# A change to a kernel

A Trainium2 kernel in raw Bass. Each change is traced through the code before it is run; then its result is given, and at the end why.

## The inputs

From the reference program:

~~~python
kernel_name = 'mk_conv_preact_d2_conv_nchw256_51a3bc'
~~~

The reference program's inputs, by name, type and shape:

~~~text
x: float32 [8, 256, 28, 28]
L0_conv_w_p1: float32 [18, 256, 3, 3]
L0_conv_b_p1: float32 [18]
L0_conv_w_m1: float32 [9, 256, 3, 3]
L0_conv_b_m1: float32 [9]
L0_conv_w_c1: float32 [1024, 256, 3, 3]
L0_conv_w_p2: float32 [18, 1024, 3, 3]
L0_conv_b_p2: float32 [18]
L0_conv_w_m2: float32 [9, 1024, 3, 3]
L0_conv_b_m2: float32 [9]
L0_conv_w_c2: float32 [256, 1024, 3, 3]
L1_conv_Wq: float32 [256, 256]
L1_conv_Wk: float32 [256, 256]
L1_conv_Wv: float32 [256, 256]
L1_conv_Wout: float32 [256, 768]
L1_conv_bout: float32 [256]
~~~

## The kernel

This version passes the check below. Parts that the changes do not touch are left out, as marked.

~~~python
from contextlib import ExitStack
import numpy as np
import concourse.bass as bass
from concourse import mybir
ALU = mybir.AluOpType
ACT = mybir.ActivationFunctionType
F32 = mybir.dt.float32
F16 = mybir.dt.float16
I32 = mybir.dt.int32
AX = mybir.AxisListType
ABSMAX = bass.bass_isa.ReduceOp.absmax
B, C, HID, S = 8, 256, 1024, 28
PIX = S * S
TAPS = 9
OFF = 3 * TAPS
RB = 4
BP = RB * S
NB = S // RB
JW = TAPS * BP
# ... lines 20 to 24 left out
HALF = PIX // 2
FAR = 2.999
GN_EPS = 1e-5
HEADS, HD = 8, 32
WINDOWS = (1, 2, 4)
VW = 2 * HD + 1
Q_UP, S_DOWN, V_UP, O_UP = 2.0 ** 15, 2.0 ** -20, 2.0 ** 8, 2.0 ** 10
NORM_EPS = 1e-6 * Q_UP * Q_UP * S_DOWN * V_UP
W_SLOTS, W_SLOT = 18, 1024
# ... lines 34 to 40 left out
def constants():
# ... lines 42 to 53 left out
    masks = np.zeros((BP, len(WINDOWS), 2 * NB - 1, RB, S), np.float16)
# ... lines 55 to 66 left out
def since(count):
    return count + START
# ... lines 69 to 78 left out
def three_passes(pe, out, lhs, rhs, start, stop):
    for i, (a, b) in enumerate(LO_HI):
        mm = pe.matmul(out, lhs(a), rhs(b), start=start and i == 0, stop=stop and i == 2,
# ... lines 82 to 130 left out
def offset_conv_pe(pe, ps, w, xp, tiles):
    steps = [(kt, n, a, b) for kt in range(tiles) for n in range(TAPS) for a, b in LO_HI]
    for half in range(2):
        for i, (kt, n, a, b) in enumerate(steps):
            g = i % 4
            top = n // 3 + half * (S // 2)
            mm = pe.matmul(ps[32 * g:32 * g + 32, half, 0:HALF], w(kt, n, a),
# ... lines 138 to 173 left out
    to = to.rearrange("r (k q) -> k r q", q=BP)
# ... lines 175 to 201 left out
        def sb(name, shape, dt=F32):
            return ctx.enter_context(nc.sbuf_tensor(name, shape, dt))
# ... lines 204 to 216 left out
class Weights:
# ... lines 218 to 241 left out
    def split_low(self, dve, inv, k):
        for c in range(W_SLOTS):
            dve.wait_ge(k.s_whi, since(c + 1))
            dve.scalar_tensor_tensor(self.half(c, 1), self.words(c + 1), inv, self.half(c, 0),
                                     ALU.mult, ALU.subtract).then_inc(k.s_wlo, 1)
def largest_weight_pool(pool, maxes, most, k):
    pool.wait_ge(k.s_wmax, since(W_SLOTS + 1))
    pool.partition_all_reduce(most[:], maxes[:, W_SLOTS:W_SLOTS + 1], 128, ABSMAX
                              ).then_inc(k.s_wmax, 1)
def offset_weights_dve(dve, wo32, wo, maxes2, most2, osc, kept, k, p, m, extra=None):
# ... lines 252 to 261 left out
    dve.scalar_tensor_tensor(osc[:, 1:2], kept.rows[:, 1:2], kept.scale_of(m, OFF), osc[:, 0:1],
                             ALU.mult, ALU.add).then_inc(k.s_osc, 1)
    dve.wait_ge(k.s_osc, since(2))
    if extra is not None:
        dve.tensor_scalar(osc[:, 1:2], osc[:, 1:2], extra, None, ALU.mult).then_inc(k.s_osc, 1)
    dve.wait_ge(k.s_wohi, since(2))
    for a, z, name in ((0, 2 * TAPS, p), (2 * TAPS, OFF, m)):
        dve.scalar_tensor_tensor(wo[:, 1, :, a:z], wo32[:, :, a:z], kept.inv_of(name),
                                 wo[:, 0, :, a:z], ALU.mult, ALU.subtract).then_inc(k.s_wolo, 1)
def offset_weights_pool(pool, maxes2, most2, k):
    pool.wait_ge(k.s_womax, since(2))
    pool.partition_all_reduce(most2[:], maxes2[:], 128, ABSMAX).then_inc(k.s_womax, 1)
# ... lines 274 to 282 left out
def stage_norm(nc, kept, wts, x, w1, woff1, boff1, consts, xT_d, pos_d):
    with ExitStack() as c:
        def sb(name, shape, dt=F32):
            return c.enter_context(nc.sbuf_tensor("n_" + name, shape, dt))
# ... lines 287 to 296 left out
        maxes, most = sb("maxes", [128, W_SLOTS + 1]), sb("most", [128, 1])
# ... lines 298 to 316 left out
        block = stage_block(nc, c)
        @block.sync
        def _(sp):
            for t, name in ((kept.grp, "grp"), (kept.ident, "ident"), (kept.sel, "sel"),
                            (kept.negq, "negq"), (kept.rows, "rows"), (p0n, "p0n")):
                sp.dma_start(t[:], consts[name]).then_inc(k.s_const, 16)
            sp.dma_start(bo[:], boff1).then_inc(k.s_const, 16)
            sp.dma_start(wo32[:], woff1).then_inc(k.s_wo, 16)
            for b in range(B):
                sp.dma_start(xs[:, :, b, :], x[b].rearrange("(k p) i j -> p k (i j)", p=128)
                             ).then_inc(s_img[b], 16)
            wts.load(sp, w1, k)
            with sp.Fori(0, B) as b:
                sp.wait_ge(k.s_xthi, since(len(TWOS) * (b + 1)))
                sp.wait_ge(k.s_xtlo, since(len(TWOS) * (b + 1)))
                sp.dma_start(xT_d[b], xt[:].rearrange("p t h c -> p (t h c)")).then_inc(k.s_xtout, 16)
                store_positions_sp(sp, b, pos_d[b], pos, msk, k)
            sp.wait_ge(k.s_xtout, since(16 * B))
            sp.wait_ge(k.s_posout, since(32 * B))
        @block.gpsimd
        def _(pool):
            pool.memset(wo[:], 0.0).then_inc(k.s_zero, 1)
            pool.memset(xp[:], 0.0).then_inc(k.s_zero, 1)
            pool.memset(reach[:], 0.0).then_inc(k.s_zero, 1)
            offset_weights_pool(pool, maxes2, most2, k)
            far_flag_pool(pool, reach, k)
            largest_weight_pool(pool, maxes, most, k)
        @block.vector
        def _(dve):
            dve.wait_ge(k.s_const, since(16 * 7))
# ... lines 347 to 349 left out
            with dve.Fori(0, B) as b:
# ... lines 351 to 366 left out
                for i, ts in enumerate(TWOS):
                    dve.wait_ge(k.s_xthi, since(len(TWOS) * b + i + 1))
                    dve.tensor_tensor(xt[:, ts, 1, :], two(psT, i, ts), xt[:, ts, 0, :],
                                      ALU.subtract).then_inc(k.s_xtlo, 1)
# ... lines 371 to 373 left out
            dve.wait_ge(k.s_wmax, since(W_SLOTS + 2))
# ... lines 375 to 377 left out
        def _(act):
            offset_weights_act(act, wo32, wo, kept, k, "p1", "m1")
            gn_statistics_act(act, gn, k)
            act.wait_ge(k.s_zero, since(3))
            act.wait_ge(k.s_const, since(16 * 7))
            act.wait_ge(k.s_osc, since(2))
            with act.Fori(0, B) as b:
                act.wait_ge(k.s_conv, since(b))
                for ct in range(CT):
                    act.wait_ge(k.s_xn, since(CT * b + ct + 1))
                    act.activation(xp[:, ct, 0, 1:1 + S, 1:1 + S],
                                   xn[:, ct, :].rearrange("p (i j) -> p i j", j=S), ACT.Copy
                                   ).then_inc(k.s_xphi, 1)
                act.wait_ge(k.s_xtout, since(16 * b))
                for i, ts in enumerate(TWOS):
                    act.wait_ge(k.s_tr, since(len(TWOS) * b + i + 1))
                    act.activation(xt[:, ts, 0, :], two(psT, i, ts), ACT.Copy).then_inc(k.s_xthi, 1)
                offsets_act(act, b, psA, psB, quarters, osc[:, 1:2], bo, offs, msk, k)
            wts.split_high(act, kept.inv_of("w1"), k)
        @block.tensor
        def _(pe):
            pe.wait_ge(k.s_const, since(16 * 7))
            gn_statistics_pe(pe, kept.grp, gn, k)
            pe.wait_ge(k.s_wolo, since(2))
            with pe.Fori(0, B) as b:
                pe.wait_ge(k.s_xn, since(CT * (b + 1)))
                pe.wait_ge(k.s_xtlo, since(len(TWOS) * b))
                for t in range(NB):
                    for ct in range(CT):
                        mm = pe.transpose(psT[:, t // 2, (t % 2) * C + ct * 128:
                                              (t % 2) * C + (ct + 1) * 128],
                                          xn[:, ct, t * BP:(t + 1) * BP], kept.ident[:])
                    if t % 2 or t == NB - 1:
                        mm.then_inc(k.s_tr, 1)
                pe.wait_ge(k.s_xplo, since(CT * (b + 1)))
                pe.wait_ge(k.s_quarters, since(2 * b))
                offset_conv_pe(pe, psA, lambda kt, n, h: wo[:, h, kt * TAPS + n, :],
                               lambda kt, h: xp[:, kt, h], CT).then_inc(k.s_conv, 1)
                sum_quarters_pe(pe, b, psB, kept.sel, quarters, k)
# ... lines 417 to 428 left out
def earlier(b, n, slots, per_image):
    return per_image * b + max(0, n - slots + 1)
def wait_both(sp, first, second):
    for _, count in (first, second):
# ... lines 433 to 436 left out
class Sampler:
    def __init__(self, nc, c, stage, kept, plan, pos_slots, g_at, g_free):
        def sb(name, shape, dt=F32):
            return c.enter_context(nc.sbuf_tensor(f"{stage}_{name}", shape, dt))
# ... lines 441 to 456 left out
    def load(self, sp, b, n, pos_d):
# ... lines 458 to 460 left out
        wait_both(sp, (k.s_col, earlier(b, n, 2, L)), (k.s_drow, rows_used))
# ... lines 462 to 466 left out
    def landed(self, eng, sems, b, m):
        L, slots = len(self.plan.loads), len(sems)
        in_slot = len(range(m % slots, L, slots))
        eng.wait_ge(sems[m % slots], since(16 * (in_slot * b + m // slots + 1)))
# ... lines 471 to 496 left out
    def dve(self, dve, b, upto):
# ... lines 498 to 500 left out
        for n in range(start, upto):
            t, m = p.pairs[n][1], p.load_of[n]
            if p.first[m] == n:
# ... lines 504 to 507 left out
                dve.tensor_tensor(self.col[:, m % self.slots, :], self.dcol[:],
                                  self.cm[:, m % 2, 1, :], ALU.mult).then_inc(k.s_col, 1)
# ... lines 510 to 523 left out
        (hi, shape), (lo, _) = self.g_at(n, 0), self.g_at(n, 1)
# ... lines 525 to 535 left out
def stage_layer1(nc, kept, wts, xT_d, pos_d, h_d):
    with ExitStack() as c:
        def sb(name, shape, dt=F32):
            return c.enter_context(nc.sbuf_tensor("l_" + name, shape, dt))
# ... lines 540 to 557 left out
        smp = Sampler(nc, c, "l", kept, None, 2, g_at, None)
        smp.g_free = lambda act, b, n: act.wait_ge(k.s_pair, since(earlier(b, n, GS, len(smp.plan.pairs))))
        block = stage_block(nc, c)
# ... lines 561 to 564 left out
        def sample_block(pe, b, plan, r):
            pairs = plan.of_unit(r)
            for n in pairs:
                pe.wait_ge(smp.k.s_glo, since(len(plan.pairs) * b + n + 1))
                t = plan.pairs[n][1]
                for ct in range(CT):
                    for h in range(2):
                        if n == pairs[0]:
                            pe.wait_ge(k.s_xolo, since(4 * NB * b + max(0, 4 * (r - 1) + 2 * ct + h + 1)))
                        mm = three_passes(pe, ps_x[:, 2 * ct + h, 0:JW // 2],
# ... lines 575 to 577 left out
                        if n == pairs[-1] and 2 * ct + h < 3:
                            mm.then_inc(k.s_xo, 1)
                mm.then_inc(k.s_pair, 1)
        @block.sync
        def _(sp):
            def store_h(b, i):
                sp.wait_ge(k.s_h, since(HT * (2 * b + i + 1)))
                for j, r in enumerate(GROUPS[i]):
                    sp.dma_start(h_d[b, r], hb[:, j].rearrange("p m q -> p (m q)")
                                 ).then_inc(k.s_hout, 16)
            def image(b, first):
                for r in range(NB):
                    if r == 2:
                        if not first:
                            store_h(b - 1, 1)
                        sp.wait_ge(k.s_pair, since(len(smp.plan.pairs) * b))
                        sp.dma_start(xt[:].rearrange("p t h c -> p (t h c)"), xT_d[b]
                                     ).then_inc(k.s_xtin, 16)
                    if r == GROUPS[1][0] + 1:
                        store_h(b, 0)
                    smp.load(sp, b, r, pos_d)
            def emit(band):
                start(band)
                image(0, True)
                with sp.Fori(1, B) as b:
                    image(b, False)
                store_h(B - 1, 1)
                sp.wait_ge(k.s_hout, since(16 * NB * B))
            both_bands(sp, kept, 0, emit)
        @block.scalar
        def _(act):
# ... lines 609 to 638 left out
        def _(dve):
# ... lines 640 to 667 left out
        def _(pe):
            def emit(band):
                start(band)
                plan = smp.plan
                with pe.Fori(0, B) as b:
                    pe.wait_ge(k.s_xtin, since(16 * (b + 1)))
                    for i, rs in enumerate(GROUPS):
                        for r in rs:
                            sample_block(pe, b, plan, r)
                        pe.wait_ge(k.s_xolo, since(4 * (NB * b + rs[-1] + 1)))
                        for m in range(HT):
                            pe.wait_ge(k.s_h, since(earlier(2 * b + i, m, 4, HT)))
                            for kt in range(CT * TAPS):
                                ct, n = divmod(kt, TAPS)
                                mm = three_passes(
                                    pe, ps_h[:, m % 4, 0:len(rs) * BP],
                                    lambda a: wts.half(kt, a)[:, m * 128:(m + 1) * 128],
                                    lambda a: xo[:, ct, a, 0:len(rs), n * BP:(n + 1) * BP],
                                    kt == 0, kt == CT * TAPS - 1)
                            mm.then_inc(k.s_conv, 1)
            both_bands(pe, kept, 0, emit)
def stage_offsets2(nc, kept, wts, w2, woff2, boff2, consts, h_d, pos_d):
    with ExitStack() as c:
        def sb(name, shape, dt=F32):
            return c.enter_context(nc.sbuf_tensor("o_" + name, shape, dt))
# ... lines 693 to 699 left out
        maxes, most = sb("maxes", [128, W_SLOTS + 1]), sb("most", [128, 1])
# ... lines 701 to 716 left out
        block = stage_block(nc, c)
# ... lines 718 to 734 left out
        def _(sp):
            sp.dma_start(p0n[:], consts["p0n"]).then_inc(k.s_const, 16)
            sp.dma_start(bo[:], boff2).then_inc(k.s_const, 16)
            sp.dma_start(wo32[:], woff2).then_inc(k.s_wo, 16)
            def load(bb, i):
                for n in range(NB * i, NB * (i + 1)):
                    sp.wait_ge(k.s_hplo, since(earlier(bb, n, HS, ROUND)))
                    sp.dma_start(hs[:, n % HS].rearrange("p m q -> p (m q)"),
                                 h_d[bb * 2 + i, n % NB]).then_inc(s_hin[n % HS], 16)
            by_image(sp, load, lambda b: store_positions_sp(sp, b, pos_d[b], pos, msk, k))
            wts.load(sp, w2, k)
            sp.wait_ge(k.s_posout, since(32 * B))
        @block.gpsimd
        def _(pool):
            pool.memset(wo[:], 0.0).then_inc(k.s_zero, 1)
            pool.partition_all_reduce(kept.hmax[:, 1:2], kept.hmax[:, 0:1], 128, ABSMAX
                                      ).then_inc(k.s_hall, 1)
            pool.memset(hp[:], 0.0).then_inc(k.s_zero, 1)
            pool.memset(reach[:], 0.0).then_inc(k.s_zero, 1)
            offset_weights_pool(pool, maxes2, most2, k)
            far_flag_pool(pool, reach, k)
            largest_weight_pool(pool, maxes, most, k)
        @block.vector
        def _(dve):
            dve.wait_ge(k.s_hall, since(1))
            power_of_two(dve, k.s_hscale, kept.hmax[:, 1:2], kept.scale_of("h"), kept.inv_of("h"))
            dve.wait_ge(k.s_const, since(16 * 2))
            offset_weights_dve(dve, wo32, wo, maxes2, most2, osc, kept, k, "p2", "m2",
                               kept.scale_of("h", OFF))
            dve.wait_ge(k.s_zero, since(3))
            def split(bb, i):
                for t in range(NB):
                    n = NB * i + t
                    dve.wait_ge(s_hin[n % HS], since(16 * (USES[n % HS] * bb + n // HS + 1)))
                    dve.tensor_scalar(hs[:, n % HS], hs[:, n % HS], kept.inv_of("h"), None,
                                      ALU.mult).then_inc(k.s_hs, 1)
                    dve.wait_ge(k.s_hphi, since(ROUND * bb + n + 1))
                    for m in range(HT):
                        ins = dve.tensor_tensor(inner(1, i, t)[:, m], as_rows(n % HS)[:, m],
                                                inner(0, i, t)[:, m], ALU.subtract)
                    ins.then_inc(k.s_hplo, 1)
            by_image(dve, split, lambda b: positions_dve(dve, b, offs, p0n, pos, reach, k))
            far_flag_dve(dve, reach, kept.rows, kept.far[:, 1:2], k)
            wts.largest(dve, maxes, k)
            dve.wait_ge(k.s_wmax, since(W_SLOTS + 2))
            power_of_two(dve, k.s_wscale, most[:], kept.scale_of("w2"), kept.inv_of("w2"))
            wts.split_low(dve, kept.inv_of("w2"), k)
        @block.scalar
        def _(act):
            offset_weights_act(act, wo32, wo, kept, k, "p2", "m2")
            act.wait_ge(k.s_zero, since(3))
            act.wait_ge(k.s_const, since(16 * 2))
            act.wait_ge(k.s_osc, since(3))
            def split(bb, i):
                if not (isinstance(bb, int) and bb == 0):
                    act.wait_ge(k.s_conv, since(2 * bb + i - 1))
                for t in range(NB):
                    n = NB * i + t
                    act.wait_ge(k.s_hs, since(ROUND * bb + n + 1))
                    for m in range(HT):
                        ins = act.activation(inner(0, i, t)[:, m], as_rows(n % HS)[:, m], ACT.Copy)
                    ins.then_inc(k.s_hphi, 1)
            by_image(act, split, lambda b: offsets_act(act, b, psA, psB, quarters, osc[:, 1:2], bo,
                                                       offs, msk, k))
            wts.split_high(act, kept.inv_of("w2"), k)
        @block.tensor
        def _(pe):
            pe.wait_ge(k.s_wolo, since(2))
            with pe.Fori(0, B // 2) as bb:
                for i in range(2):
                    b = 2 * bb + i
                    pe.wait_ge(k.s_hplo, since(NB * (b + 1)))
                    pe.wait_ge(k.s_quarters, since(2 * b))
                    offset_conv_pe(pe, psA, lambda kt, n, h: wo[:, h, kt * TAPS + n, :],
                                   lambda kt, h: hp[:, i, kt, h], HT).then_inc(k.s_conv, 1)
                    sum_quarters_pe(pe, b, psB, kept.sel, quarters, k)
def stage_layer2(nc, kept, wts, h_d, pos_d, x, x1_d):
    with ExitStack() as c:
        def sb(name, shape, dt=F32):
            return c.enter_context(nc.sbuf_tensor("m_" + name, shape, dt))
# ... lines 815 to 819 left out
        YS = 4
# ... lines 821 to 842 left out
        def g_at(n, h):
            u, _, r = smp.plan.pairs[n]
            at = (r - now["units"][u][1][0]) * BP
            return g[:, u % 2, h, :, at:at + BP], lambda v: v.rearrange("p (k q) -> p k q", q=BP)
        def g_free(act, b, n):
            u = smp.plan.pairs[n][0]
            act.wait_ge(k.s_unit, since(earlier(b, u, 2, len(now["units"]))))
        smp = Sampler(nc, c, "m", kept, None, 4, g_at, g_free)
        block = stage_block(nc, c)
# ... lines 852 to 854 left out
        def pieces(u):
            rs = now["units"][u][1]
# ... lines 857 to 863 left out
        def _(sp):
# ... lines 865 to 867 left out
            def emit(band):
                start(band)
                U = len(now["units"])
                def image(b, first):
                    done = 0
                    for u in range(U):
                        sp.wait_ge(k.s_hhlo, since(earlier(b, u, 2, U)))
# ... lines 875 to 892 left out
        def hin(eng, b, u, U):
            eng.wait_ge(s_hin[u % 2], since(16 * (len(range(u % 2, U, 2)) * b + u // 2 + 1)))
        def used(eng, b, y, U):
            n = y - YS
            if n < 0:
                eng.wait_ge(k.s_unit, since(U * b))
            elif n % NY == NY - 1:
                eng.wait_ge(k.s_unit, since(U * b + n // NY + 1))
            else:
                eng.wait_ge(k.s_out, since((NY - 1) * (U * b + n // NY) + n % NY + 1))
        @block.scalar
        def _(act):
            def emit(band):
                start(band)
                U = len(now["units"])
                def split(b, u):
                    hin(act, b, u, U)
                    act.wait_ge(k.s_y, since(NY * earlier(b, u, 2, U)))
                    act.activation(hh[:, u % 2, 0].rearrange("p m q -> p (m q)"), hs[:, u % 2],
                                   ACT.Copy, scale=kept.inv_of("h")).then_inc(k.s_hhhi, 1)
                with act.Fori(0, B) as b:
                    split(b, 0)
                    smp.act(act, b, smp.plan.of_unit(0)[-1] + 1)
                    for u in range(U):
                        ahead = smp.plan.of_unit(u + 1) if u + 1 < U else []
                        for j, (n0, nt) in enumerate(YC):
# ... lines 919 to 921 left out
                            act.activation(ys[:, y % YS, 0, 0:nt * C], ps_y[:, y % YS, 0:nt * C],
                                           ACT.Copy).then_inc(k.s_yhi, 1)
# ... lines 924 to 930 left out
        def _(dve):
# ... lines 932 to 934 left out
            def emit(band):
                start(band)
                U = len(now["units"])
                def split(b, u):
                    dve.wait_ge(k.s_hhhi, since(U * b + u + 1))
                    dve.scalar_tensor_tensor(hh[:, u % 2, 1].rearrange("p m q -> p (m q)"),
                                             hs[:, u % 2], kept.inv_of("h"),
                                             hh[:, u % 2, 0].rearrange("p m q -> p (m q)"),
                                             ALU.mult, ALU.subtract).then_inc(k.s_hhlo, 1)
                with dve.Fori(0, B) as b:
                    split(b, 0)
                    smp.dve(dve, b, smp.plan.of_unit(0)[-1] + 1)
                    for u in range(U):
                        ahead = smp.plan.of_unit(u + 1) if u + 1 < U else []
                        for j, (n0, nt) in enumerate(YC):
# ... lines 950 to 956 left out
                            if ahead and 1 <= j <= len(ahead):
                                smp.dve(dve, b, ahead[j - 1] + 1)
                    smp.dves = 0
                    dve.wait_ge(k.s_unit, since(U * (b + 1)))
                    dve.wait_ge(k.s_xin, since(16 * (b + 1)))
                    for mt in range(CT):
                        for i, grp in enumerate(GROUPS):
                            w = len(grp) * BP
                            into = xr[:, mt, grp[0] * BP:grp[0] * BP + w]
                            dve.scalar_tensor_tensor(into, ps_o[:, 2 * mt + i, 0:w], sw[:, 0:1],
                                                     into, ALU.mult, ALU.add).then_inc(k.s_fin, 1)
            both_bands(dve, kept, 1, emit)
        @block.tensor
        def _(pe):
            def emit(band):
                start(band)
                U = len(now["units"])
                def products(b, u, j):
# ... lines 975 to 978 left out
                    pe.wait_ge(k.s_ylo, since(earlier(b, y, YS, NY * U)))
                    for m in range(HT):
                        at = 4096 * j + m * nt * C
                        mm = three_passes(pe, ps_y[:, y % YS, 0:nt * C],
# ... lines 983 to 986 left out
                    mm.then_inc(k.s_y, 1)
                def sample(b, u, j, begun):
                    n0, nt = YC[j]
                    y = NY * u + j
                    if j == 0:
                        pe.wait_ge(smp.k.s_glo, since(len(smp.plan.pairs) * b
                                   + smp.plan.of_unit(u)[-1] + 1))
# ... lines 994 to 996 left out
                    for d in range(nt):
                        for mt in range(CT):
                            for i, cols, at in pieces(u):
                                first = (mt, i) not in begun
                                begun.add((mt, i))
                                mm = three_passes(
# ... lines 1003 to 1006 left out
                    mm.then_inc(k.s_unit if j == NY - 1 else k.s_out, 1)
                with pe.Fori(0, B) as b:
                    begun = set()
                    steps = [(u, j) for u in range(U) for j in range(NY)]
                    products(b, 0, 0)
                    for n, (u, j) in enumerate(steps):
                        if n + 1 < len(steps):
                            products(b, *steps[n + 1])
                        sample(b, u, j, begun)
            both_bands(pe, kept, 1, emit)
def stage_attention(nc, kept, ins, x1_d, qk_d, out):
    with ExitStack() as c:
        def sb(name, shape, dt=F32):
            return c.enter_context(nc.sbuf_tensor("a_" + name, shape, dt))
        def psum(name, shape, dt=F32):
            return c.enter_context(nc.psum_tensor("a_" + name, shape, dt))
        NW, KT = len(WINDOWS), len(WINDOWS) * CT
        CW = NW * VW
        reaches = [window_blocks(S // w) for w in WINDOWS]
        def reached(w, t):
            return [r for r in range(NB) if reaches[w][0] <= r - t <= reaches[w][1]]
        wide = [max(len(reached(w, t)) for t in range(NB)) * BP for w in range(NW)]
        xb = sb("x", [128, 2, CT, PIX])
        xn = sb("xn", [128, CT, PIX])
        xh = sb("xh", [128, CT, 2, PIX], F16)
        gn = gn_buffers(sb)
        cur = sb("cur", [128, 2 * CT])
        wqkv = sb("wqkv", [128, 2, CT, 3, C], F16)
        wo = sb("wo", [128, 2, KT, C], F16)
        maxes, most = sb("maxes", [128, 4]), sb("most", [128, 4])
        so = sb("so", [128, 1])
        bo = sb("bo", [128, CT])
        qf = sb("qf", [128, 2, PIX])
        qh = sb("qh", [128, 2 * CT, 2, PIX], F16)
        stacks = sb("stacks", [96, 2, HEADS, PIX], F16)
# ... lines 1042 to 1049 stand in the diff
        num = sb("num", [BP, NB * NW, HD])
        o = sb("o", [128, NB * NW, C])
        ot = sb("ot", [128, KT, 2, PIX], F16)
        sq = ot[0:BP].rearrange("p k h q -> p (k h q)").bitcast(F32)[:, 0:NB * C]
        w32 = o[:].rearrange("p a b -> p (a b)")
        w32qkv = w32[:, 0:CT * 3 * C].rearrange("p (t i o) -> p t i o", t=CT, i=3)
        w32o = w32[:, CT * 3 * C:CT * 3 * C + KT * C].rearrange("p (t o) -> p t o", t=KT)
        ps_s = psum("ps_s", [128, 2, 2, 512])
        ps_a = psum("ps_a", [128, 4, 512])
# ... lines 1059 to 1077 stand in the diff
        def _(sp):
            sp.dma_start(w32qkv, ins["wqkv"]).then_inc(k.s_w, 16)
            sp.dma_start(w32o, ins["wout"]).then_inc(k.s_w, 16)
            sp.dma_start(bo[:], ins["bout"]).then_inc(k.s_const, 16)
            sp.dma_start(masks[:], ins["masks"]).then_inc(k.s_const, 16)
            for b in range(B):
                if b >= 2:
                    sp.wait_ge(k.s_gn, since(2 * CT * (b - 1)))
# ... lines 1086 to 1088 left out
            with sp.Fori(0, B) as b:
# ... lines 1090 to 1095 left out
                wait_both(sp, (k.s_qout, 32 * (b + 1)), (k.s_s, NS * b))
                for i, order in enumerate(((0, 0, 1), (0, 1, 0))):
                    for j, h in enumerate(order):
                        for m in range(CT):
                            src = qk_d[i, m].rearrange("(a d) h q -> d a h q", d=HD)[:, :, h, :]
                            sp.dma_start(stacks[HD * j:HD * (j + 1), i, m * 4:(m + 1) * 4, :], src
                                         ).then_inc(k.s_stack, 16)
                sp.wait_ge(k.s_ybias, since(CT * (b + 1)))
# ... lines 1104 to 1135 stand in the diff
                              ).then_inc(k.s_num, 1)
            dve.wait_ge(k.s_den, since(g + 1))
            dve.reciprocal(rec[:, 1, :], rec[:, 0, :]).then_inc(k.s_rec, 1)
            dve.wait_ge(k.s_rec, since(g + 1))
            dve.wait_ge(k.s_num, since(g + 1))
            dve.wait_ge(k.s_tr, since(2 * KT * b))
            dve.tensor_tensor(o[0:BP, :, head * HD:(head + 1) * HD], num[:],
                              rec[:, 1, :].unsqueeze(2).broadcast_to([BP, NB * NW, HD]),
                              ALU.mult).then_inc(k.s_o, 1)
        @block.vector
        def _(dve):
            dve.wait_ge(k.s_w, since(32))
            for i in range(3):
                dve.tensor_reduce(maxes[:, i:i + 1], w32qkv[:, :, i, :], AX.XY, ALU.max,
                                  apply_absolute_value=True).then_inc(k.s_wmax, 1)
            dve.tensor_reduce(maxes[:, 3:4], w32o, AX.XY, ALU.max, apply_absolute_value=True
                              ).then_inc(k.s_wmax, 1)
            dve.wait_ge(k.s_wmax, since(5))
            a = SCALES["q"]
            power_of_two(dve, k.s_wscale, most[:], kept.scale[:, a:a + 4], kept.inv[:, a:a + 4])
            dve.tensor_scalar(so[:], kept.scale_of("o"), 1 / O_UP, None, ALU.mult).then_inc(k.s_so, 1)
            dve.wait_ge(k.s_so, since(1))
            for i, name in enumerate(NAMES):
                dve.wait_ge(k.s_whi, since(i + 1))
                dve.scalar_tensor_tensor(wqkv[:, 1, :, i, :], w32qkv[:, :, i, :], kept.inv_of(name),
                                         wqkv[:, 0, :, i, :], ALU.mult, ALU.subtract
                                         ).then_inc(k.s_wlo, 1)
            dve.wait_ge(k.s_whi, since(4))
            dve.scalar_tensor_tensor(wo[:, 1], w32o, kept.inv_of("o"), wo[:, 0], ALU.mult,
                                     ALU.subtract).then_inc(k.s_wlo, 1)
            gn_statistics_dve(dve, s_img, lambda ct, b: xb[:, b % 2, ct, :], gn, k)
            dve.wait_ge(k.s_const, since(32))
            dve.wait_ge(k.s_wlo, since(4))
            with dve.Fori(0, B) as b:
# ... lines 1170 to 1173 left out
                for ct in range(CT):
                    dve.tensor_scalar(xn[:, ct, :], xb[:, 0, ct, :], cur[:, ct:ct + 1],
                                      cur[:, CT + ct:CT + ct + 1], ALU.subtract, ALU.mult
                                      ).then_inc(k.s_xn, 1)
                for ct in range(CT):
                    dve.wait_ge(k.s_xhi, since(CT * b + ct + 1))
                    dve.tensor_tensor(xh[:, ct, 1, :], xn[:, ct, :], xh[:, ct, 0, :], ALU.subtract
                                      ).then_inc(k.s_xlo, 1)
                for i in range(2 * CT):
                    dve.wait_ge(k.s_qhi, since(2 * CT * b + i + 1))
                    dve.scalar_tensor_tensor(qh[:, i, 1, :], qf[:, i % 2, :], Q_UP, qh[:, i, 0, :],
                                             ALU.mult, ALU.subtract).then_inc(k.s_qlo, 1)
                dve.wait_ge(k.s_vf, since(NB * (b + 1)))
                dve.wait_ge(k.s_y, since(2 * CT * b))
                flat = vf[:].rearrange("p t c -> p (t c)")
                dve.tensor_tensor(sq, flat, flat, ALU.mult).then_inc(k.s_sq, 1)
                dve.wait_ge(k.s_sq, since(b + 1))
                dve.tensor_reduce(norm[:, 0, :], sq.rearrange("p (h d) -> p h d", d=HD), AX.X,
                                  ALU.add).then_inc(k.s_n2, 1)
                dve.wait_ge(k.s_n1, since(b + 1))
                dve.tensor_scalar(norm[:, 1, :], norm[:, 1, :], 1e-12, None, ALU.max
                                  ).then_inc(k.s_rn, 1)
                dve.wait_ge(k.s_rn, since(2 * b + 1))
                dve.reciprocal(norm[:, 1, :], norm[:, 1, :]).then_inc(k.s_rn, 1)
                dve.wait_ge(k.s_rn, since(2 * b + 2))
                by_head = flat.rearrange("p (h d) -> p h d", d=HD)
                dve.tensor_tensor(by_head, by_head, norm[:, 1, :].unsqueeze(2)
                                  .broadcast_to([BP, NB * HEADS, HD]), ALU.mult).then_inc(k.s_vn, 1)
                vv = v[:].rearrange("p t h d -> p (t h) d")
# ... lines 1203 to 1225 stand in the diff
                    for i, grp in enumerate(GROUPS):
                        n = 2 * kt + i
                        a, w = grp[0] * BP, len(grp) * BP
                        dve.wait_ge(k.s_othi, since(2 * KT * b + n + 1))
                        dve.scalar_tensor_tensor(ot[:, kt, 1, a:a + w], ps_s[:, kt % 2, i, 0:w],
                                                 O_UP, ot[:, kt, 0, a:a + w], ALU.mult,
                                                 ALU.subtract).then_inc(k.s_otlo, 1)
                dve.wait_ge(k.s_yout, since(16 * b))
                for mt in range(CT):
                    for i, grp in enumerate(GROUPS):
                        a, w = grp[0] * BP, len(grp) * BP
                        dve.wait_ge(k.s_y, since(2 * CT * b + 2 * mt + i + 1))
                        dve.scalar_tensor_tensor(xb[:, 1, mt, a:a + w], ps_a[:, 2 * mt + i, 0:w],
                                                 so[:, 0:1], xb[:, 0, mt, a:a + w], ALU.mult,
                                                 ALU.add).then_inc(k.s_ysum, 1)
        @block.scalar
        def _(act):
            act.wait_ge(k.s_wscale, since(3))
            for i, name in enumerate(NAMES):
                act.activation(wqkv[:, 0, :, i, :], w32qkv[:, :, i, :], ACT.Copy,
                               scale=kept.inv_of(name)).then_inc(k.s_whi, 1)
            act.activation(wo[:, 0], w32o, ACT.Copy, scale=kept.inv_of("o")).then_inc(k.s_whi, 1)
            gn_statistics_act(act, gn, k)
            act.wait_ge(k.s_const, since(32))
            with act.Fori(0, B) as b:
                for ct in range(CT):
                    act.wait_ge(k.s_xn, since(CT * b + ct + 1))
                    act.activation(xh[:, ct, 0, :], xn[:, ct, :], ACT.Copy).then_inc(k.s_xhi, 1)
                act.wait_ge(k.s_qout, since(32 * b))
                for i in range(2 * CT):
                    act.wait_ge(k.s_qk, since(2 * CT * b + i + 1))
                    act.wait_ge(k.s_qlo, since(earlier(b, i, 2, 2 * CT)))
                    act.activation(in_two(qf[:, i % 2, :]), halves(ps_s[:, i % 2]), ACT.Sigmoid,
                                   scale=kept.scale_of(NAMES[i // CT])).then_inc(k.s_sig, 1)
                    act.wait_ge(k.s_sig, since(2 * CT * b + i + 1))
                    act.activation(qh[:, i, 0, :], qf[:, i % 2, :], ACT.Copy, scale=Q_UP
                                   ).then_inc(k.s_qhi, 1)
                act.wait_ge(k.s_vlo, since(b))
                for t in range(NB):
                    act.wait_ge(k.s_vps, since(NB * b + t + 1))
                    act.activation(vf[:, t, :], ps_a[0:BP, t % 4, 0:C], ACT.Copy,
                                   scale=kept.scale_of("v", BP)).then_inc(k.s_vf, 1)
                act.wait_ge(k.s_n2, since(b + 1))
                act.activation(norm[:, 1, :], norm[:, 0, :], ACT.Sqrt).then_inc(k.s_n1, 1)
                act.wait_ge(k.s_vn, since(b + 1))
                act.wait_ge(k.s_av, since(HEADS * b))
                act.activation(v[:].rearrange("p t h d -> p (t h) d")[:, :, 0:HD],
                               vf[:].rearrange("p t (h d) -> p (t h) d", d=HD), ACT.Copy, scale=V_UP
                               ).then_inc(k.s_vhi, 1)
# ... lines 1275 to 1282 stand in the diff
                sums(act, b, HEADS - 1)
                for kt in range(KT):
                    for i, grp in enumerate(GROUPS):
                        n = 2 * kt + i
                        a, w = grp[0] * BP, len(grp) * BP
                        act.wait_ge(k.s_tr, since(2 * KT * b + n + 1))
                        act.activation(ot[:, kt, 0, a:a + w], ps_s[:, kt % 2, i, 0:w], ACT.Copy,
                                       scale=O_UP).then_inc(k.s_othi, 1)
                for mt in range(CT):
                    act.wait_ge(k.s_ysum, since(2 * CT * b + 2 * mt + 2))
                    act.activation(xb[:, 1, mt, :], xb[:, 1, mt, :], ACT.Identity,
                                   bias=bo[:, mt:mt + 1]).then_inc(k.s_ybias, 1)
        @block.tensor
        def _(pe):
            gn_statistics_pe(pe, kept.grp, gn, k)
            pe.wait_ge(k.s_wlo, since(4))
# ... lines 1299 to 1308 stand in the diff
                pe.wait_ge(k.s_otlo, since(2 * KT * b))
                for i in range(2 * CT):
                    pe.wait_ge(k.s_qhi, since(earlier(b, i, 2, 2 * CT)))
                    which, mt = divmod(i, CT)
                    for h in range(2):
                        for ct in range(CT):
                            mm = three_passes(
                                pe, ps_s[:, i % 2, h, 0:HALF],
                                lambda a: wqkv[:, a, ct, which, mt * 128:(mt + 1) * 128],
                                lambda a: xh[:, ct, a, h * HALF:(h + 1) * HALF], ct == 0,
                                ct == CT - 1)
                    mm.then_inc(k.s_qk, 1)
                pe.wait_ge(k.s_ysum, since(2 * CT * b))
                for t in range(NB):
                    pe.wait_ge(k.s_vf, since(earlier(b, t, 4, NB)))
                    for ct in range(CT):
                        mm = three_passes(pe, ps_a[0:BP, t % 4, 0:C],
                                          lambda a: xh[:, ct, a, t * BP:(t + 1) * BP],
                                          lambda a: wqkv[:, a, ct, 2, :], ct == 0, ct == CT - 1)
                    mm.then_inc(k.s_vps, 1)
                pe.wait_ge(k.s_stack, since(192 * (b + 1)))
                pe.wait_ge(k.s_qlo, since(2 * CT * (b + 1)))
# ... lines 1331 to 1352 stand in the diff
                                begun.add(r // 2)
                    mm.then_inc(k.s_avt if t < NB - 1 else k.s_av, 1)
                for kt in range(KT):
                    pe.wait_ge(k.s_o, since(HEADS * (b + 1)))
                    pe.wait_ge(k.s_otlo, since(2 * KT * b + max(0, 2 * (kt - 1))))
                    for i, grp in enumerate(GROUPS):
                        for j, r in enumerate(grp):
                            w, ct = divmod(kt, CT)
                            mm = pe.transpose(ps_s[:, kt % 2, i, j * BP:(j + 1) * BP],
                                              o[0:BP, r * NW + w, ct * 128:(ct + 1) * 128],
# ... lines 1363 to 1369 stand in the diff
                        for kt in range(KT):
                            mm = three_passes(pe, ps_a[:, 2 * mt + i, 0:w],
                                              lambda a_: wo[:, a_, kt, mt * 128:(mt + 1) * 128],
                                              lambda a_: ot[:, kt, a_, a:a + w], kt == 0,
                                              kt == KT - 1)
                        mm.then_inc(k.s_y, 1)
def build(nc, ins, out, upto=9, shown=()):
# ... lines 1377 to 1379 left out
    xT_d = dram("xT_d", [B, BP, NB * 2 * C], F16)
# ... lines 1381 to 1383 left out
    x1_d = dram("x1_d", [B, 128, CT * PIX])
    q_d = dram("q_d", [2, CT, 128, 2, PIX], F16)
# ... lines 1386 to 1401 left out
def launch_arrays(x, w_p1, b_p1, w_m1, b_m1, w_c1, w_p2, b_p2, w_m2, b_m2, w_c2, Wq, Wk, Wv, Wout, bout):
# ... lines 1403 to 1409 left out
    qkv = np.stack([w.T for w in (Wq, Wk, Wv)], 0).reshape(3, CT, 128, C).transpose(2, 1, 0, 3)
# ... lines 1411 to 1430 left out
~~~

## The check

Each version is built for the chip and then run in the instruction-level simulator with its race detector on. The run must end, and the outputs must be finite and agree with the reference within bounds. A version can fail by a data race, a semaphore race, a deadlock, NaN or inf, wrong values, a read of memory that it has not written, or a refusal by the build. The simulator fills memory that was never written with NaN and refuses most reads of bytes that still belong to an earlier tile.

## Change 1, to the kernel above

~~~diff
--- before.py
+++ after.py
@@ -1042,8 +1042,10 @@
         vf = sb("vf", [BP, NB, C])
         norm = sb("norm", [BP, 2, NB * HEADS])
         v = sb("v", [BP, NB, HEADS, VW], F16)
-        sh = sb("sh", [BP, 2, 2, PIX], F16)
-        sm = [sb(f"sm{w}", [BP, 2, 2, wide[w]], F16) for w in range(NW)]
+        SS = 3
+        sh = sb("sh", [BP, SS, 2, PIX], F16)
+        sm = [sb(f"sm{w}", [BP, SS, 2, wide[w]], F16) for w in range(NW)]
+        POOLS = 1
         masks = sb("masks", [BP, NW, (2 * NB - 1) * BP], F16)
         av = sb("av", [BP, NB * NW, VW])
         rec = sb("rec", [BP, 2, NB * NW])
@@ -1059,19 +1061,25 @@
         class Sem:
             (s_const, s_w, s_wmax, s_wscale, s_whi, s_wlo, s_gn, s_gmm, s_sqrt, s_so, s_ones, s_x,
              s_cur, s_xn, s_xhi, s_xlo, s_qk, s_sig, s_qhi, s_qlo, s_qout, s_stack, s_vps, s_vf,
-             s_sq, s_n2, s_n1, s_rn, s_vn, s_vhi, s_vlo, s_s, s_shi, s_slo, s_sm, s_avt, s_av,
+             s_sq, s_n2, s_n1, s_rn, s_vn, s_vhi, s_vlo, s_s, s_shi, s_slo, s_sm, s_smp, s_avt, s_av,
              s_avs, s_den, s_rec, s_num, s_o, s_tr, s_othi, s_otlo, s_y, s_ysum, s_ybias, s_yout) = semaphores(
                 nc, "a",
                 "const w wmax wscale whi wlo gn gmm sqrt so ones x cur xn xhi xlo qk sig qhi qlo "
-                "qout stack vps vf sq n2 n1 rn vn vhi vlo s shi slo sm avt av avs den rec num o "
+                "qout stack vps vf sq n2 n1 rn vn vhi vlo s shi slo sm smp avt av avs den rec num o "
                 "tr othi otlo y ysum ybias yout")
         k = Sem
         s_img = [semaphore(nc, f"a_x{b}") for b in range(B)]
         gn.ps_mean, gn.ps_var = ps_a[:, 0, 0:B * CT], ps_a[:, 1, 0:B * CT]
         block = stage_block(nc, c)
+        BANKS = (NB + 1) // 2
         NS = HEADS * NB
         def halves(ps):
             return ps[:, :, 0:HALF]
+        def flat_s(n):
+            return ps_s[0:BP, n % 2].rearrange("p h q -> p (h q)")
+        def columns(w, t):
+            rs = reached(w, t)
+            return rs[0] * BP, (rs[-1] + 1) * BP
         def in_two(t):
             return t.rearrange("p (h q) -> p h q", q=HALF)
         @block.sync
@@ -1104,32 +1112,45 @@
                 sp.dma_start(out[b].rearrange("(k p) i j -> p k (i j)", p=128), xb[:, 1]
                              ).then_inc(k.s_yout, 16)
             sp.wait_ge(k.s_yout, since(16 * B))
-        @block.gpsimd
-        def _(pool):
-            pool.memset(v[:, :, :, HD:HD + 1], V_UP).then_inc(k.s_ones, 1)
-            pool.wait_ge(k.s_wmax, since(4))
-            pool.partition_all_reduce(most[:], maxes[:], 128, ABSMAX).then_inc(k.s_wmax, 1)
-        NAMES = ("q", "k", "v")
         def used_masked(eng, b, n):
-            m = n - 2
+            m = n - SS
             if m < 0:
                 eng.wait_ge(k.s_av, since(HEADS * b))
             elif m % NB == NB - 1:
                 eng.wait_ge(k.s_av, since(HEADS * b + m // NB + 1))
             else:
                 eng.wait_ge(k.s_avt, since((NB - 1) * (HEADS * b + m // NB) + m % NB + 1))
+        def mask(eng, n, w):
+            t = n % NB
+            a, z = columns(w, t)
+            m = (reached(w, t)[0] - t + NB - 1) * BP
+            return eng.tensor_tensor(sm[w][:, n % SS, :, 0:z - a], sh[:, n % SS, :, a:z],
+                                     masks[:, w, m:m + z - a].unsqueeze(1)
+                                     .broadcast_to([BP, 2, z - a]), ALU.mult)
+        @block.gpsimd
+        def _(pool):
+            pool.memset(v[:, :, :, HD:HD + 1], V_UP).then_inc(k.s_ones, 1)
+            pool.wait_ge(k.s_wmax, since(4))
+            pool.partition_all_reduce(most[:], maxes[:], 128, ABSMAX).then_inc(k.s_wmax, 1)
+            pool.wait_ge(k.s_const, since(32))
+            with pool.Fori(0, B) as b:
+                for n in range(NS):
+                    pool.wait_ge(k.s_slo, since(NS * b + n + 1))
+                    used_masked(pool, b, n)
+                    mask(pool, n, POOLS).then_inc(k.s_smp, 1)
+        NAMES = ("q", "k", "v")
         def sums(act, b, head):
             g = HEADS * b + head
             act.wait_ge(k.s_av, since(g + 1))
             act.wait_ge(k.s_o, since(g))
             flat = av[:].rearrange("p a d -> p (a d)")
-            act.activation(flat[:, 0:6 * CW].rearrange("p (x y) -> p x y", y=2 * CW),
-                           ps_a[0:BP, 0:3, 0:2 * CW], ACT.Copy).then_inc(k.s_avs, 1)
-            act.activation(flat[:, 6 * CW:7 * CW], ps_a[0:BP, 3, 0:CW], ACT.Copy
-                           ).then_inc(k.s_avs, 1)
+            for i in range(BANKS):
+                n = min(2, NB - 2 * i) * CW
+                act.activation(flat[:, 2 * i * CW:2 * i * CW + n], ps_a[0:BP, i, 0:n], ACT.Copy
+                               ).then_inc(k.s_avs, 1)
         def attention(dve, b, head):
             g = HEADS * b + head
-            dve.wait_ge(k.s_avs, since(2 * g + 2))
+            dve.wait_ge(k.s_avs, since(BANKS * (g + 1)))
             dve.tensor_scalar(rec[:, 0, :], av[:, :, HD], NORM_EPS, None, ALU.add
                               ).then_inc(k.s_den, 1)
             dve.tensor_tensor(num[:], av[:, :, 0:HD], av[:, :, HD + 1:VW], ALU.add
@@ -1203,23 +1224,22 @@
                 dve.wait_ge(k.s_vhi, since(b + 1))
                 dve.scalar_tensor_tensor(vv[:, :, HD + 1:VW], by_head, V_UP, vv[:, :, 0:HD],
                                          ALU.mult, ALU.subtract).then_inc(k.s_vlo, 1)
-                for n in range(NS):
-                    head, t = divmod(n, NB)
-                    dve.wait_ge(k.s_shi, since(NS * b + n + 1))
-                    dve.scalar_tensor_tensor(in_two(sh[:, n % 2, 1, :]), halves(ps_s[0:BP, n % 2]),
-                                             S_DOWN, in_two(sh[:, n % 2, 0, :]), ALU.mult,
-                                             ALU.subtract).then_inc(k.s_slo, 1)
-                    dve.wait_ge(k.s_slo, since(NS * b + n + 1))
-                    used_masked(dve, b, n)
+                for n in range(NS + 1):
+                    if n < NS:
+                        a, z = columns(0, n % NB)
+                        dve.wait_ge(k.s_shi, since(NS * b + n + 1))
+                        dve.scalar_tensor_tensor(sh[:, n % SS, 1, a:z], flat_s(n)[:, a:z], S_DOWN,
+                                                 sh[:, n % SS, 0, a:z], ALU.mult, ALU.subtract
+                                                 ).then_inc(k.s_slo, 1)
+                    if n == 0:
+                        continue
+                    dve.wait_ge(k.s_slo, since(NS * b + n))
+                    used_masked(dve, b, n - 1)
                     for w in range(NW):
-                        rs = reached(w, t)
-                        a, z = rs[0] * BP, (rs[-1] + 1) * BP
-                        m = (rs[0] - t + NB - 1) * BP
-                        dve.tensor_tensor(sm[w][:, n % 2, :, 0:z - a], sh[:, n % 2, :, a:z],
-                                          masks[:, w, m:m + z - a].unsqueeze(1)
-                                          .broadcast_to([BP, 2, z - a]), ALU.mult
-                                          ).then_inc(k.s_sm, 1)
-                    if t == 1 and head:
+                        if w != POOLS:
+                            mask(dve, n - 1, w).then_inc(k.s_sm, 1)
+                    head, t = divmod(n - 1, NB)
+                    if t == 2 and head:
                         attention(dve, b, head - 1)
                 attention(dve, b, HEADS - 1)
                 for kt in range(KT):
@@ -1275,8 +1295,10 @@
                 for n in range(NS):
                     head, t = divmod(n, NB)
                     act.wait_ge(k.s_s, since(NS * b + n + 1))
-                    act.wait_ge(k.s_sm, since(NW * earlier(b, n, 2, NS)))
-                    act.activation(in_two(sh[:, n % 2, 0, :]), halves(ps_s[0:BP, n % 2]), ACT.Copy,
+                    act.wait_ge(k.s_sm, since((NW - 1) * earlier(b, n, SS, NS)))
+                    act.wait_ge(k.s_smp, since(earlier(b, n, SS, NS)))
+                    a, z = columns(0, t)
+                    act.activation(sh[:, n % SS, 0, a:z], flat_s(n)[:, a:z], ACT.Copy,
                                    scale=S_DOWN).then_inc(k.s_shi, 1)
                     if t == 1 and head:
                         sums(act, b, head - 1)
@@ -1299,10 +1321,11 @@
             def scores(b, n):
                 head, t = divmod(n, NB)
                 pe.wait_ge(k.s_slo, since(earlier(b, n, 2, NS)))
+                rs = columns(0, t)
                 for h in range(2):
-                    mm = pe.matmul(ps_s[0:BP, n % 2, h, 0:HALF],
-                                   stacks[:, 1, head, t * BP:(t + 1) * BP],
-                                   stacks[:, 0, head, h * HALF:(h + 1) * HALF], start=True, stop=True)
+                    a, z = max(rs[0], 512 * h), min(rs[1], 512 * (h + 1))
+                    mm = pe.matmul(flat_s(n)[:, a:z], stacks[:, 1, head, t * BP:(t + 1) * BP],
+                                   stacks[:, 0, head, a:z], start=True, stop=True)
                 mm.then_inc(k.s_s, 1)
             with pe.Fori(0, B) as b:
                 pe.wait_ge(k.s_xlo, since(CT * (b + 1)))
@@ -1331,22 +1354,26 @@
                 pe.wait_ge(k.s_vf, since(NB * (b + 1)))
                 pe.wait_ge(k.s_vlo, since(b + 1))
                 scores(b, 0)
+                scores(b, 1)
                 for n in range(NS):
                     head, t = divmod(n, NB)
-                    if n + 1 < NS:
-                        scores(b, n + 1)
+                    if n + 2 < NS:
+                        scores(b, n + 2)
                     if t == 0:
                         begun = set()
-                        if head:
-                            pe.wait_ge(k.s_avs, since(2 * (HEADS * b + head)))
-                    for w in range(NW):
-                        pe.wait_ge(k.s_sm, since(NW * (NS * b + n) + w + 1))
+                    for w in (0, 2, 1):
+                        if w == POOLS:
+                            pe.wait_ge(k.s_smp, since(NS * b + n + 1))
+                        else:
+                            pe.wait_ge(k.s_sm, since((NW - 1) * (NS * b + n) + (1 if w == 0 else 2)))
                         rs = reached(w, t)
                         for r in rs:
+                            if head and r // 2 not in begun:
+                                pe.wait_ge(k.s_avs, since(BANKS * (HEADS * b + head - 1) + r // 2 + 1))
                             at = (r % 2) * CW + w * VW
                             for h, cols in ((0, VW), (1, HD + 1)):
                                 mm = pe.matmul(ps_a[0:BP, r // 2, at:at + cols],
-                                               sm[w][:, n % 2, h, (r - rs[0]) * BP:
+                                               sm[w][:, n % SS, h, (r - rs[0]) * BP:
                                                      (r - rs[0] + 1) * BP],
                                                v[:, t, head, 0:cols], start=r // 2 not in begun,
                                                stop=True, skip_group_check=True)
@@ -1363,7 +1390,7 @@
                                               kept.ident[0:BP, 0:BP])
                         mm.then_inc(k.s_tr, 1)
                 pe.wait_ge(k.s_otlo, since(2 * KT * (b + 1)))
-                pe.wait_ge(k.s_avs, since(2 * HEADS * (b + 1)))
+                pe.wait_ge(k.s_avs, since(BANKS * HEADS * (b + 1)))
                 for mt in range(CT):
                     for i, grp in enumerate(GROUPS):
                         a, w = grp[0] * BP, len(grp) * BP
~~~

### Trace

1. The hunks, in order.
- Buffers: `sh` and `sm[w]` go from 2 slots to `SS = 3`; `POOLS = 1`.
- New semaphore `s_smp`; helpers `BANKS` (4), `flat_s`, `columns`.
- `used_masked` looks back `SS` steps; `mask` is factored out; GpSimd gains a loop that masks window 1.
- `sums` makes 4 copies, one per bank of `ps_a`; `attention` waits for `BANKS * (g + 1)`.
- VectorE loop: the low half of step n, then the masks of step n − 1 for windows 0 and 2; `attention` moves to `t == 2`.
- ScalarE: waits on `s_sm` and `s_smp`, reads `flat_s(n)[:, a:z]`.
- `scores` writes `flat_s(n)[:, a:z]`, split at column 512.
- TensorE: scores two ahead, windows in order (0, 2, 1), `s_avs` waits per bank, final wait `BANKS * HEADS * (b + 1)`.

2. Numbers: BP = 112, NB = 7, PIX = 784, NS = 56, VW = 65, CW = 195. WINDOWS[0] = 1 gives `window_blocks(28)`. That function is left out. Its reach sets `columns(0, t)`; a window of side 28 is the whole image, which would give (0, 784). With that, `scores` writes 0:512 in bank `2*(n%2)` and 512:784 in the next bank, 512 and 272 fp32 columns, each inside one bank. The flat read `[:, 0:784]` covers exactly those columns, so no unwritten PSUM is read, and score column q lands in `sh` column q as before.

3. Space. `sh` grows by 2·784·2 = 3136 bytes; each `sm[w]` by at most 3136, so at most 12,544 in all. The stage's larger printed buffers, bytes per partition: xb 12,544; xn 6,272; xh 6,272; wqkv 6,144; wo 6,144; qf 6,272; qh 12,544; stacks 25,088; vf 7,168; norm 448; v 7,280; sh 9,408; sm at most 28,224; masks 8,736; av 5,460; num 2,688; o 21,504; ot 18,816. The sum is about 191,000 bytes. The size of `kept` is left out, so the total cannot be formed.

4. GpSimd operands. `mask(pool, n, 1)` reads `sh` and `masks` and writes `sm[1]`, all SBUF, fp16, 112 partitions from partition 0; no PSUM operand. `masks` is covered by `pool.wait_ge(k.s_const, since(32))`, both DMAs together. The low half of `sh` is covered by `s_slo ≥ NS*b + n + 1`, and that VectorE instruction itself waited for `s_shi`, so the high half is ordered too.

5. Reuse of `sh` slot n % 3. ScalarE at n = 3, b = 0: `earlier(0, 3, 3, 56)` = 1, so `s_sm ≥ 2` and `s_smp ≥ 1`: all three masks of step 0 are done. At n = 0, b = 1: `s_sm ≥ 112`, `s_smp ≥ 56`, the totals of image 0. VectorE's write of the low half follows `s_shi`, hence those waits. Closed by the two `act.wait_ge` lines.

6. Reuse of `sm` slot. Step 3: m = 0, `s_avt ≥ 1`. Step 9: m = 6, `s_av ≥ 1`. Step 10: m = 7, `s_avt ≥ 6 + 0 + 1 = 7`, the seventh `s_avt`, from step 7. Both VectorE and GpSimd call it. TensorE waits `s_sm ≥ 2n + 1` for window 0, `2n + 2` for window 2, matching VectorE's order, and `s_smp ≥ n + 1`. Each semaphore has a single producing engine.

7. Reuse of `ps_s`. `scores(b, n + 2)` waits `s_slo ≥ earlier(b, n+2, 2, NS)` = NS·b + n + 1, so VectorE's read of step n is finished, and ScalarE's read came before it through `s_shi`. ScalarE on step n + 1 and TensorE on n + 2 use opposite bank pairs.

8. Deadlock? TensorE at n needs slo(n), masks(n). VectorE issues masks(n) in trip n + 1, behind slo(n+1), which needs shi(n+1), which needs scores(n+1), issued in TensorE trip n − 1. At the head change: ScalarE calls `sums(0)` after shi(8), needing `s_av ≥ 1` from TensorE step 6, which needs slo(6), masks(6), shi(7): all earlier. TensorE step 7 needs slo(8) and `s_avs`, both available. `attention(0)` sits in VectorE trip 10 after masks(9), which need `s_av ≥ 1`; `sums(1)` waits `s_o ≥ 1` after shi(15), far later. No cycle appears. Last trip n = 56 masks step 55, then `attention(7)` waits `s_avs ≥ 32(b+1)`, the count after `sums(act, b, HEADS - 1)`.

9. `start=` flags. The condition stays `r // 2 not in begun`. Window 0 goes first and, if it reaches all rows, opens all four banks at t = 0. Windows 2 and 1 use disjoint columns at `w * VW`, so swapping them changes nothing in the written-bits.

10. `ps_a` at the head change, the new per-bank wait. ScalarE issues four copies back to back: copy i reads `ps_a[0:BP, i, 0:n]`, n = 390, 390, 390, 195, and each adds 1 to `s_avs`. For head 1, b = 0, TensorE waits `s_avs ≥ 1` before r = 0 (bank 0), `≥ 2` before r = 2 (bank 1), `≥ 3` before r = 4, `≥ 4` before r = 6. So TensorE writes bank 0 while ScalarE may still be reading banks 1 to 3 of the same tensor. Does that collide? The Trainium skill, "PSUM — Partial Sum Buffer", places the collision at bank × quadrant and says different banks run clean. Each `ps_a[:, i]` is 512 fp32, one bank. The increments ride on the activations, and that page gives ScalarE's queue as strict FIFO; all increments come from that one engine. Count i + 1 stands for copy i. Closed by the `r // 2 + 1` term.

11. Head 0 has no `s_avs` wait. The V products reuse `ps_a` after `s_ysum`, and `pe.wait_ge(k.s_vf, since(NB * (b + 1)))` precedes the loop, so ScalarE's reads of those banks are over. The output projection waits `s_avs ≥ 32(b+1)`, the full count.

12. `av` and `rec`/`num`. `sums` waits `s_o ≥ g`, so `attention(g − 1)` has read `av`. The four copies fill `flat` 0:390, 390:780, 780:1170, 1170:1365, the whole 21·65. Moving `attention` one step later leaves its own waits intact.

13. VectorE neighbours. slo(n) writes slot n % 3 while masks(n − 1) read slot (n−1) % 3, after `s_slo ≥ NS*b + n`. The last VectorE read of `ps_s` is slo(55). The transposes into `ps_s` wait `s_o ≥ HEADS*(b+1)`, raised by a VectorE instruction downstream of masks(55), which waited for slo(55). GpSimd's mask(55) precedes TensorE step 55, hence the next image's writes.

14. Weighing. No printed line gives a certain fault. Open points: the reach of window 0 (a narrower one could make `a:z` empty or reversed in `scores`, a build refusal), the SBUF total with up to 12.5 KB added, and the broadcast fp16 multiply on GpSimd. The riskiest new access is TensorE's write to bank `r // 2` of `ps_a` during `sums`, closed by `pe.wait_ge(k.s_avs, since(BANKS * (HEADS * b + head - 1) + r // 2 + 1))`. The forecast is a pass, with a build refusal the likeliest alternative.

Verdict before the run: it passes the check (chance of passing: 70 in 100).

### Result

The version passed the check.

## Why change 1 passed

A near version read memory that it had not written, or went out of bounds:

~~~text
RuntimeError: Attempt to read data for sbuf tensor a_sm0 (id: 103) accessed memory that's potentially conflicting with
  - m_gh (line 814, 
~~~

From that version to this one:

~~~diff
--- before.py
+++ after.py
@@ -1374,5 +1374,5 @@
                             for h, cols in ((0, VW), (1, HD + 1)):
                                 mm = pe.matmul(ps_a[0:BP, r // 2, at:at + cols],
-                                               sm[w][:, n % 2, h, (r - rs[0]) * BP:
+                                               sm[w][:, n % SS, h, (r - rs[0]) * BP:
                                                      (r - rs[0] + 1) * BP],
                                                v[:, t, head, 0:cols], start=r // 2 not in begun,
~~~

The point of risk is the slot index of `sm`. `mask` writes `sm[w][:, n % SS, :, 0:z - a]` with `SS = 3`. `used_masked` with `m = n - SS` orders only the reuse of slot n % 3. The rule comes from the code: the reader must name the slot the writer filled. `sm[w][:, n % SS, h, ...]` in TensorE's matmul does so.

The near version kept `n % 2`. Steps 0 and 1 agree with the writer. Step 2 reads slot 0, filled for t = 0, while its own masks sit in slot 2. `mask` writes only `z - a` columns. A read wider than the earlier write reaches bytes that still belong to `m_gh` of `stage_layer2`, which is the message on `a_sm0`. The step is likely n = 2; the message does not name it.

This implies that window 0 reaches fewer blocks at t = 0 than later (`window_blocks` is left out), since a full reach would have filled slots 0 and 1 at once. In the earlier passing kernel `n % 2` was safe because the writer used it too. The scores hold because `scores`, ScalarE and VectorE all take `columns(0, t)`. On a chip the near version would multiply by stale masked scores (not run).

The trace in hindsight. Steps 5 to 10 decided the forecast, and their counts recount correctly. The trace never quoted TensorE's `sm[w][:, n % SS, ...]`: step 1 omits it and step 6 takes it for granted. Step 2 guessed at the left-out `window_blocks`. Its "would give (0, 784)" is likely false at t = 0, because the `a_sm0` message needs a narrower write there, probably ending at 560 or 672. Step 9's "opens all four banks at t = 0" rested on that guess; bank 3 then opens at a later t. Step 13's "last VectorE read of `ps_s`" holds only for the score loop, since VectorE reads `ps_s[:, kt % 2, i, 0:w]` again for the low half of `ot`, after the transposes. The pass settles the three doubts of step 14 for the build and simulator: no refusal in `scores`, SBUF fits, and the GpSimd multiply is accepted.

To carry over. When the slot count of a rotating buffer changes, check that the modulus in every writer, every reader and every look-back wait is the new one. Where the written width varies by step, a stale slot index can also reach bytes that were never written.
